# A change to a kernel

A Trainium2 kernel in raw Bass. Each change is traced through the code before it is run; then its result is given, and at the end why.

## The inputs

The reference program's inputs, by name, type and shape:

~~~text
x: float32 [512, 512]
src: int32 [16896]
dst: int32 [16896]
edge_type_2: int32 [16896]
L0_gnn_Wq: float32 [512, 512]
L0_gnn_bq: float32 [512]
L0_gnn_Wk: float32 [512, 512]
L0_gnn_bk: float32 [512]
L0_gnn_Wv: float32 [512, 512]
L0_gnn_bv: float32 [512]
L0_gnn_Wo: float32 [512, 512]
L0_gnn_bo: float32 [512]
L0_gnn_W1: float32 [512, 1024]
L0_gnn_b1: float32 [1024]
L0_gnn_W2: float32 [1024, 512]
L0_gnn_b2: float32 [512]
L0_gnn_g1: float32 [512]
L0_gnn_be1: float32 [512]
L0_gnn_g2: float32 [512]
L0_gnn_be2: float32 [512]
L1_gnn_lin_W: float32 [512, 512]
L1_gnn_lin_b: float32 [512]
L1_gnn_lin_a: float32 [512]
L1_gnn_conv_W1: float32 [2, 512, 512]
L1_gnn_conv_b1: float32 [2, 512]
L1_gnn_conv_a: float32 [2]
L1_gnn_conv_W2: float32 [2, 512, 512]
L1_gnn_conv_b2: float32 [2, 512]
L1_gnn_bn_gamma: float32 [2, 512]
L1_gnn_bn_beta: float32 [2, 512]
L2_gnn_W: float32 [512, 512]
L2_gnn_b: float32 [512]
L3_gnn_basis1: float32 [30, 512, 512]
L3_gnn_att1: float32 [2, 30]
L3_gnn_gate_w1: float32 [2, 512, 1]
L3_gnn_root1: float32 [512, 512]
L3_gnn_bias1: float32 [512]
L3_gnn_basis2: float32 [30, 512, 512]
L3_gnn_att2: float32 [2, 30]
L3_gnn_gate_w2: float32 [2, 512, 1]
L3_gnn_root2: float32 [512, 512]
L3_gnn_bias2: float32 [512]
~~~

## The kernel

This version passes the check below. Parts that the changes do not touch are left out, as marked.

~~~python
from contextlib import ExitStack
import concourse.bass as bass
import numpy as np
from concourse import mybir
F32 = mybir.dt.float32
F32R = mybir.dt.float32r
BF16 = mybir.dt.bfloat16
F16 = mybir.dt.float16
I32 = mybir.dt.int32
ALU = mybir.AluOpType
ACT = mybir.ActivationFunctionType
P = 128
N = 512
D = 512
C = D // P
HEADS = 8
HD = D // HEADS
EDGES = 16896
ECH = EDGES // P
LN_EPS = 1e-5
FIELDS = 2 * C
FBITS = 3
UNIT_BITS = FBITS * (FIELDS - 1)
TOO_MANY = 1.0e6
NEVER = -1.0e30
HOT = 16
FIRST_TILE, TILE_EVERY = 0, 16
TILE_LAG = 14
def act_hots(n):
    return n * 15 // 32
def on_act(n):
    return act_hots(n + 1) > act_hots(n)
assert EDGES % P == 0 and FBITS * FIELDS <= 24
BASES = 30
RELS = 2
KB = C * BASES
Q = RELS * C
COLT = 4
UNITS = P // COLT
BATCH = 4
BATCHES = UNITS // BATCH
SLOTS = 3
OWN_HEADS = 5
EARLY_UNITS = 8
EXTRAS = ((12, 13), (57, 58))
def in_extra(n):
    return any(n in pair for pair in EXTRAS)
RING_UNITS = [n for n in range(2 * UNITS) if not in_extra(n)]
STEP_UNITS = (1, 2, 3, 3, 3, 3, 3, 2)
ATTENTION_BATCHES = (EARLY_UNITS + sum(STEP_UNITS)) // BATCH + 1
WEIGHTS = ("q", "k", "v", "o", "f1a", "f1b", "f2a", "f2b", "lin",
           "c1_0", "c2_0", "c1_1", "c2_1", "gcn", "root1", "root2")
PLACE = {"q": 0, "k": 1, "v": 2, "o": 3, "f1a": "landing", "f1b": "hT", "f2a": "landing", "f2b": "hT", "lin": 3,
         "c1_0": 1, "c2_0": "hT", "c1_1": "landing", "c2_1": "hT", "gcn": "landing", "root1": 2,
         "root2": 3}
PARTS = {"f1a": (0, "k_psum", C), "f1b": (1, "o_psum", C), "f2a": ("f2a", "weight_parts", 2 * C),
         "f2b": ("f2b", "ff1_psum", C), "lin": (1, "ff1_psum", 2 * C),
         "c1_0": (0, "ff2_psum", C), "c2_0": (1, "lin_psum", C), "c1_1": (0, "c1_0_psum", C),
         "c2_1": (1, "c2_0_psum", C), "gcn": (0, "c1_1_psum", C), "root1": (None, "agg2_psum", C), "root2": (None, "root_psum", C)}
IN_PARTS = tuple(PARTS)
LAST_READ = {"f1a": ("q_psum", C), "f1b": ("v_psum", C), "f2a": ("weight_parts", C),
             "f2b": ("weight_parts", 2 * C), "c1_0": ("ff1_psum", C), "lin": ("ff1_psum", 2 * C),
             "c2_0": ("ff2_psum", C), "c1_1": ("ff2_psum", C),
             "c2_1": ("weight_parts", 7 * C), "gcn": ("weight_parts", 8 * C),
             "root1": ("x5", C), "root2": ("c2_1_psum", C)}
AGG2_BANKS = (0, 1, 4, 5)
T_ORDER = ("h1T", "ff1", "ff1_second", "hT2", "agg0", "agg1", "agg2")
ROWS = ("bv", "bo", "g1", "be1", "b2", "g2", "be2", "lin_b", "lin_a", "gcn_b", "bias1", "bias2")
RSLOTS = 5
COLS = {}
for _name, _n in (("bq", C), ("bk", C), ("b1", 2 * C), ("c1b", 2 * C), ("c2b", 2 * C), ("gam", 2 * C),
                  ("bet", 2 * C), ("gw1", RELS * C), ("gw2", RELS * C)):
    COLS[_name] = sum(n for _, n in COLS.values()), _n
NCOLS = sum(n for _, n in COLS.values())
def build(nc, x, src, dst, etype, weights, rows, cols, alphas, att, basis, scratch, out):
    with ExitStack() as ctx:
        def sb(name, shape, dt=F32):
            return ctx.enter_context(nc.sbuf_tensor(name, shape, dt))
        names = {}
        def sem(name):
            if name not in names:
                names[name] = ctx.enter_context(nc.semaphore(name))
            return names[name]
        bank = [ctx.enter_context(nc.psum_tensor(f"bank{i}", [P, N], F32)) for i in range(4)]
        sbank = ctx.enter_context(nc.psum_tensor("sbank", [P, HEADS, N // 2], F32))
        bank += [sbank[:, 2 * i:2 * i + 2, :].rearrange("p a n -> p (a n)") for i in range(4)]
        def places(*uses):
            made = []
            for use in uses[:-1]:
                with ExitStack() as early:
                    made += [early.enter_context(nc.sbuf_tensor(*t)) for t in use]
            return made + [ctx.enter_context(nc.sbuf_tensor(*t)) for t in uses[-1]]
# ... lines 93 to 102 left out
        gate_rows = hT
        vr, adjT, xT_hi, xT_lo = places(
            [("vr", [P, C, D], F32), ("adjT", [P, C, N], F32)],
            [("xT_hi", [P, C, D], F32R), ("xT_lo", [P, C, D], F32R)])
        s01, y0_hi, y0_lo = places(
            [("s01", [P, 2 * C, D], F32)],
            [("y0_hi", [P, C, D], F32R), ("y0_lo", [P, C, D], F32R)])
        s0, s1 = s01[:, 0:C, :], s01[:, C:2 * C, :]
        bring, w_hi, w_lo = places(
            [("bring", [P, BATCH, COLT, D], F32)],
            [("w_hi", [P, 2 * C, D], F32R), ("w_lo", [P, 2 * C, D], F32R)])
        stage, attw, _, landing, y1_hi, y1_lo = places(
            [("stage", [P, SLOTS, D], F32), ("attw", [P, 2, BATCH, 32], F32),
             ("unused2", [P, D - 2 * BATCH * 32], F32), ("landing", [P, C, D], F32)],
            [("y1_hi", [P, C, D], F32R), ("y1_lo", [P, C, D], F32R)])
        wring01, w0_hi, w0_lo = places(
# ... lines 119 to 154 left out
        digits = s01[:, :, :].bitcast(I32)
        def col(name, i=0, n=1):
            at = COLS[name][0]
            return colsb[:, at + i:at + i + n]
        gate_scratch = scratch[1, UNITS - BATCH, 0:2 * RELS, :]
        def row(name):
            return rring[:, ROWS.index(name) % RSLOTS, :]
        def weight(name):
            slot = PLACE[name]
            if slot in ("hT", "landing"):
                return (hT if slot == "hT" else landing)[:, :, :]
            return (wring01, wring23)[slot // 2][:, slot % 2, :, :]
        def stored(slot, groups):
            return sum(b % SLOTS == slot for b in range(groups)) * 16
        def weight_parts(name):
            if PARTS[name][0] is None:
                return root_hi, root_lo
            if name == "f2a":
                return xT_lo, y1_lo
            if name == "f2b":
                return w0_hi, hT_r
            return ((w0_hi, w0_lo), (w1_hi, w1_lo))[PARTS[name][0]]
        def need_row(eng, name):
            i = ROWS.index(name)
            eng.wait_ge(sem(f"row_slot{i % RSLOTS}_loaded"), 16 * (i // RSLOTS + 1))
        def need_weight(eng, name):
            place = [w for w in WEIGHTS if PLACE[w] == PLACE[name]]
            eng.wait_ge(sem(f"weight_{PLACE[name]}_loaded"), 16 * (place.index(name) + 1))
        def unit_bank(b):
            if b < EARLY_UNITS // BATCH:
                return bank[6 - b]
            return bank[(2 if b < ATTENTION_BATCHES else 6) + b % 2]
        def unit_place(n):
            if n in EXTRAS[0]:
                return weight("qk"[n - EXTRAS[0][0]])
            if n in EXTRAS[1]:
                return landing[:, :, :] if n == EXTRAS[1][0] else s0
            return bring[:, RING_UNITS.index(n) % BATCH, :, :]
        def wait_unit(pe, n):
            for i, pair in enumerate(EXTRAS):
                if n in pair:
                    pe.wait_ge(sem("extras_loaded"), 32 * (i + 1))
                    return
            r = RING_UNITS.index(n)
            pe.wait_ge(sem(f"basis{r % BATCH}_loaded"), 16 * (r // BATCH + 1))
        def v_bank(c):
            return 3 if c else 2
        def place_of(h):
            return 4 * (h // 4) + 2 * (h % 2) + h % 4 // 2
        def probs_of(it):
            return s01[:, (it % 2) * C:(it % 2 + 1) * C, :].rearrange("p c (a n) -> p (c a) n", a=2)
        def st(use, c, a, b=None):
            return stat[:, use, c, a:(a + 1 if b is None else b)]
        def norms(use, c):
            return 2 * C + 2 * c + use - 1 if use in (2, 3) else use * C + c + 1
        def blk(t, c):
            return slice(c * t, (c + 1) * t)
        with nc.Block() as block:
            @block.sync
            def _(sp):
                for c in (0, 2):
                    sp.dma_start(xr[:, c, :], x[:, c, :]).then_inc(sem(f"x{c}_loaded"), 16)
                sp.dma_start(colsb[:, :], cols).then_inc(sem("cols_loaded"), 16)
                sp.dma_start(alph[:, :], alphas.partition_broadcast(P)).then_inc(sem("cols_loaded"), 16)
                sp.wait_ge(sem("att_ready"), 1)
                basis_rows = basis.rearrange("n k j o -> (n k) j o")
                for layer in range(2):
                    for c in range(C):
                        for r in range(RELS):
                            q = r * C + c
                            sp.dma_start(attw[c * BASES:(c + 1) * BASES, layer, 0, q:q + 1],
                                         att[layer, r, :].rearrange("(b a) -> b a", a=1)).then_inc(
                                             sem("att_loaded"), 16)
                def load_unit(n, done):
                    rows = P if n + 1 < 2 * UNITS else KB
                    sp.dma_start(unit_place(n)[0:rows, :, :],
                                 basis_rows[n * KB:n * KB + rows, :, :]).then_inc(sem(done), 16)
                for n in range(2 * UNITS + 2 * BATCH):
                    if n < 2 * UNITS and not in_extra(n):
                        r = RING_UNITS.index(n)
                        if r >= BATCH:
                            sp.wait_ge(sem("basis_used"), RING_UNITS[r - BATCH] + 1)
                        load_unit(n, f"basis{r % BATCH}_loaded")
                    if n + 1 == EXTRAS[0][0]:
                        sp.wait_ge(sem("k_psum"), C)
                        for m in EXTRAS[0]:
                            load_unit(m, "extras_loaded")
                    elif n + 1 == EXTRAS[1][0]:
                        sp.wait_ge(sem("weight_parts"), (IN_PARTS.index("gcn") + 1) * C)
                        load_unit(EXTRAS[1][0], "extras_loaded")
                        sp.wait_ge(sem("c1_1"), C)
                        load_unit(EXTRAS[1][1], "extras_loaded")
                    if n % BATCH == BATCH - 1 and n >= 3 * BATCH - 1:
                        b = n // BATCH - 2
                        sp.wait_ge(sem("stage_ready"), b + 1)
                        layer, g = divmod(b, BATCHES)
                        if b == 2 * BATCHES - 1:
                            sp.wait_ge(sem("gate_rows"), 16 * 2 * RELS)
                        sp.dma_start(scratch[layer].rearrange("(j u) q o -> j u q o", j=COLT)[
                            :, g * BATCH:(g + 1) * BATCH, :, :].rearrange("j g q o -> j (g q) o"),
                            stage[:, b % SLOTS, :]).then_inc(sem(f"w_stored{b % SLOTS}"), 16)
                for c in range(C):
                    sp.wait_ge(sem("rel1_out_sum"), c + 1)
                    sp.dma_start(out[:, c, :], hr[:, c, :]).then_inc(sem("out_stored"), 16)
                sp.wait_ge(sem("out_stored"), 16 * C)
            @block.gpsimd
            def _(pool):
                pool.memset(eps[:, :], LN_EPS).then_inc(sem("small"), 1)
                pool.memset(zeros[:, :], 0.0).then_inc(sem("zeros"), 1)
                pool.memset(attw[:, :, :, :], 0.0).then_inc(sem("att_ready"), 1)
                pool.iota(iota[:, :], [[1, N]], base=0, channel_multiplier=0,
                          allow_small_or_imprecise_dtypes=True).then_inc(sem("iota"), 1)
                pool.memset(ones[:, :], 1.0).then_inc(sem("small"), 1)
                pool.memset(ident[:, :], 0.0).then_inc(sem("ident"), 1)
                pool.wait_ge(sem("ident"), 1)
                pool.affine_select(out=ident[:, :], in_=ident[:, :], compare_op=ALU.not_equal, fill=1.0,
                                   base=0, pattern=[[-1, P]], channel_multiplier=1).then_inc(sem("ident"), 1)
                for i in range(4):
                    pool.dma_start(weight(WEIGHTS[i]), weights[i]).then_inc(sem(f"weight_{i}_loaded"), 16)
                pool.wait_ge(sem("att_loaded"), 16 * 2 * Q)
                for g in range(1, BATCH):
                    pool.tensor_copy(attw[0:KB, :, g, blk(Q, g)], attw[0:KB, :, 0, 0:Q]).then_inc(
                        sem("att_ready"), 1)
                for i in range(RSLOTS):
                    pool.dma_start(row(ROWS[i]), rows[i, :].partition_broadcast(P)).then_inc(
                        sem(f"row_slot{i}_loaded"), 16)
                def load_weight(name):
                    i = WEIGHTS.index(name)
                    last, tiles = LAST_READ[name]
                    pool.wait_ge(sem(last), tiles)
                    pool.dma_start(weight(name), weights[i]).then_inc(sem(f"weight_{PLACE[name]}_loaded"), 16)
                def load_row(name, last):
                    i = ROWS.index(name)
                    pool.wait_ge(sem(last), C)
                    pool.dma_start(row(name), rows[i, :].partition_broadcast(P)).then_inc(
                        sem(f"row_slot{i % RSLOTS}_loaded"), 16)
                def load_w(layer):
                    for slot in range(SLOTS):
                        pool.wait_ge(sem(f"w_stored{slot}"), stored(slot, (layer + 1) * BATCHES))
                    if layer:
                        pool.wait_ge(sem("w_lo"), RELS)
                    else:
                        pool.wait_ge(sem("gcn_psum"), C)
                    pool.dma_start(qkw[:, :, :], scratch[layer]).then_inc(sem("w_loaded"), 16)
# ... lines 299 to 304 left out
                def scale_heads(it):
                    sc = probs_of(it)
                    pool.wait_ge(sem("row_inverse"), 2 * it + 2)
                    pool.tensor_tensor(sc[:, OWN_HEADS:, :], sc[:, OWN_HEADS:, :],
                                       row_sum[:, 1:2, :].to_broadcast([P, HEADS - OWN_HEADS, N // 2]),
                                       ALU.mult).then_inc(sem("pool_probs"), 1)
# ... lines 311 to 320 left out
                load_weight("f2b")
                load_row("gcn_b", "h1_plus_b2")
                for n in ("c1_0", "lin"):
                    load_weight(n)
                load_row("bias1", "x1")
                load_row("bias2", "x_plus")
                for n in ("c2_0", "c1_1", "c2_1", "gcn"):
                    load_weight(n)
                pool.wait_ge(sem("gate_rows_gathered"), 16 * 2 * RELS)
                pool.wait_ge(sem("weight_parts"), (IN_PARTS.index("c2_1") + 1) * C)
                for i in range(2 * RELS):
                    pool.dma_start(gate_rows[:, i, :], gate_scratch[i, :].partition_broadcast(P)).then_inc(
                        sem("gate_rows"), 16)
                load_weight("root1")
                load_w(0)
                load_weight("root2")
                load_w(1)
            @block.scalar
            def _(act):
                def root(use, c):
                    act.wait_ge(sem("var"), norms(use, c))
                    act.activation(st(use, c, 8), st(use, c, 7), ACT.Sqrt, bias=eps[:, :]).then_inc(sem("std"), 1)
                def relu_norm(use, c, done):
                    root(use, c)
                    act.wait_ge(sem(f"nbias{use}"), c + 1)
                    act.activation(hr[:, c, :], xr[:, c, :], ACT.Relu, scale=st(use, c, 9),
                                   bias=st(use, c, 10)).then_inc(sem(done), 1)
                def turn(done, dest, c, base=4, banks=2):
                    act.wait_ge(sem(done + "_psum"), c + 1)
                    act.copy(dest[:, :, blk(P, c)],
                             bank[base + c % banks][:, :].rearrange("p (f n) -> p f n", f=C)).then_inc(
                                 sem("T_hi" if done in T_ORDER else done), 1)
                def split_weight(name):
                    need_weight(act, name)
                    act.wait_ge(sem(PARTS[name][1]), PARTS[name][2])
                    if name == "f1a":
                        act.wait_ge(sem("basis_used"), EXTRAS[0][1] + 1)
                    for k in range(C):
                        act.copy(weight_parts(name)[0][:, k, :], weight(name)[:, k, :]).then_inc(
                            sem("weight_hi"), 1)
                def take(done, dest, c, bias=0.0, func=ACT.Identity, b=None):
                    act.wait_ge(sem(done + "_psum"), c + 1)
                    at = AGG2_BANKS[c] if done == "agg2" else c % C
                    act.activation(dest, bank[at][:, :], func, bias=bias).then_inc(
                        sem("T_hi" if done in T_ORDER else b or done), 1)
                unit = iter(range(2 * UNITS))
                def stage_units(n):
                    for u in (next(unit) for _ in range(n)):
                        if u % BATCH < BATCH - 1:
                            continue
                        b = u // BATCH
                        act.wait_ge(sem("basis_used"), u + 1)
                        if b >= SLOTS:
                            act.wait_ge(sem(f"w_stored{b % SLOTS}"), stored(b % SLOTS, b))
                        act.copy(stage[:, b % SLOTS, :], unit_bank(b)[:, :]).then_inc(
                            sem("stage_ready"), 1)
                def qk_take(t):
                    which, c = divmod(t, C)
                    if which == 0:
                        act.wait_ge(sem("never_bq8"), 2)
                        act.wait_ge(sem("q_psum"), c + 1)
                        act.activation(qT[:, c, :], bank[c][:, :], ACT.Identity, scale=HD ** -0.5,
                                       bias=bq8[:, c:c + 1]).then_inc(sem("q"), 1)
                    else:
                        take("k", kT[:, c, :], c, col("bk", c))
                def distances(i):
                    n = my_chunks[i]
                    if i >= 2:
                        act.wait_ge(sem("act_hot_ready"), i - 1)
                    act.activation(distance[:, i % 2, :], iota[:, 0:P], ACT.Abs, scale=-1.0,
                                   bias=dst_lo[:, n:n + 1]).then_inc(sem("distance"), 1)
                my_chunks = [n for n in range(ECH) if on_act(n)]
                for c in (1, 3):
# ... lines 394 to 398 left out
                def relu0(c):
                    act.wait_ge(sem("nbias0"), c + 1)
                    act.activation(hr[:, c, :], xr[:, c, :], ACT.Relu, scale=st(0, c, 9),
                                   bias=st(0, c, 10)).then_inc(sem("h0"), 1)
# ... lines 403 to 438 left out
                def exps(it):
                    for half in range(2):
                        act.wait_ge(sem("centred"), 2 * it + half + 1)
                        sc = probs_of(it)[:, 4 * half:4 * half + 4, :]
                        act.activation(sc, sc, ACT.Exp).then_inc(sem("exped"), 1)
                def invert(it):
                    act.wait_ge(sem("row_sum"), it + 1)
                    if it:
                        act.wait_ge(sem("probs"), it)
                        act.wait_ge(sem("pool_probs"), it)
                    act.activation(row_sum[:, 1, :], row_sum[:, 0, :], ACT.Ln).then_inc(sem("row_inverse"), 1)
                    act.wait_ge(sem("row_inverse"), 2 * it + 1)
                    act.activation(row_sum[:, 1, :], row_sum[:, 1, :], ACT.Exp, scale=-1.0).then_inc(
                        sem("row_inverse"), 1)
                def take_scores(it):
                    act.wait_ge(sem("scores_psum"), 4 * it + 2)
                    act.copy(softmax_tmp[:, :, :], sbank[:, 0:4, :]).then_inc(sem("scores"), 1)
                def take_ao(half_n):
                    act.wait_ge(sem("pv_used"), C * (half_n + 1))
                    for j in range(2):
                        act.copy(qT[:, 2 * j:2 * j + 2, blk(N // 2, half_n)],
                                 bank[j][:, :].rearrange("p (a n) -> p a n", a=2)).then_inc(sem("ao"), 1)
# ... lines 461 to 507 left out
                def batch_norm(l, c):
                    act.wait_ge(sem(f"bnb{l}"), c + 1)
                    act.activation(s1[:, c, :], s1[:, c, :], ACT.Relu, scale=st(4 + l, c, 10),
                                   bias=st(4 + l, c, 11)).then_inc(sem(f"bn{l}"), 1)
                def x3_hi(c):
                    act.wait_ge(sem("x3_psum"), c + 1)
                    act.copy(x_hi[:, :, blk(P, c)],
                             bank[4 + c % 2][:, :].rearrange("p (f n) -> p f n", f=C)).then_inc(sem("x3_hi"), 1)
# ... lines 516 to 521 left out
                for l in range(2):
                    for c in range(C):
                        take(f"c1_{l}", s0[:, c, :], c, col("c1b", l * C + c), b=f"c1_{l}_sum")
                    if l == 0:
                        stage_units(4)
                    split_weight("gcn" if l else "c1_1")
                    take(f"c2_{l}", s1[:, 0, :], 0, col("c2b", l * C))
                    take(f"c2_{l}", s1[:, 1, :], 1, col("c2b", l * C + 1))
# ... lines 530 to 536 left out
                    if l == 0:
# ... lines 538 to 550 left out
                        stage_units(2)
                    else:
                        root(5, 3)
                        batch_norm(1, 2)
# ... lines 555 to 571 left out
                def gates(layer):
                    act.wait_ge(sem("gates"), RELS * C * (layer + 1))
                    act.activation(gate[:, layer, :, :], gate_sum[:, layer, :, :], ACT.Sigmoid).then_inc(
                        sem("sigmoid"), 1)
                def rel_turn(layer, c):
                    act.wait_ge(sem(f"relT{layer}_psum"), c + 1)
                    turned = bank[4 + c % 2][:, :].rearrange("p (f n) -> p f n", f=C)
                    act.copy(xT_hi[:, :, blk(P, c)], turned).then_inc(sem("xT_hi"), 1)
                def Y_hi(layer, rel):
                    for c in range(C):
                        act.wait_ge(sem("sigmoid"), layer + 1)
                        act.wait_ge(sem("Y_psum"), (layer * RELS + rel) * C + c + 1)
                        act.activation(Y_parts[rel][0][:, c, :], bank[C + c][:, :], ACT.Copy,
                                       scale=gate[:, layer, c, rel:rel + 1]).then_inc(sem("Y_hi"), 1)
                def split_w(layer, rel):
                    if layer:
                        act.wait_ge(sem("Y_psum"), (rel + 1) * C)
                    else:
                        act.wait_ge(sem("basis_used"), 2 * UNITS)
                    act.wait_ge(sem("w_loaded"), 16 * (layer + 1))
                    act.copy(w_hi[:, blk(C, rel), :], qkw[:, blk(C, rel), :]).then_inc(sem("w_hi"), 1)
                act.wait_ge(sem("weight_parts"), (IN_PARTS.index("gcn") + 1) * C)
                def relu7(c):
                    act.wait_ge(sem("nbias7"), c + 1)
                    act.activation(hr[:, c, :], xr[:, c, :], ACT.Relu, scale=st(7, c, 9),
                                   bias=st(7, c, 10)).then_inc(sem("h_rel0"), 1)
# ... lines 598 to 626 left out
            def _(dve):
                steps = [0]
                def step(ins):
                    steps[0] += 1
                    ins.then_inc(sem("dve_step"), 1)
                    return steps[0]
                def after(n):
                    dve.wait_ge(sem("dve_step"), n)
                def one_hots(n):
                    if n >= HOT:
                        dve.wait_ge(sem("hot_used"), n - HOT + 1)
                    if not on_act(n):
                        dve.tensor_scalar(hot_d[:, n % HOT, :], iota[:, 0:P], dst_lo[:, n:n + 1],
                                          weight_f[:, n:n + 1], ALU.is_equal, ALU.mult).then_inc(
                                              sem("hot_ready"), 1)
                    dve.tensor_scalar(hot_s[:, n % HOT, :], iota[:, :], src_f[:, n:n + 1], None,
                                      ALU.is_equal).then_inc(sem("hot_ready"), 1)
                def norm_stats(use, t, c):
                    after(step(dve.bn_stats(st(use, c, 0, 6), t)))
                    norm_aggr(use, c)
                def norm_aggr(use, c):
                    dve.bn_aggr(st(use, c, 6, 8), st(use, c, 0, 6)).then_inc(sem("var"), 1)
                def rstd(use, c):
                    dve.wait_ge(sem("std"), norms(use, c))
                    after(step(dve.reciprocal(st(use, c, 9), st(use, c, 8))))
                def nbias(use, c):
                    rstd(use, c)
                    dve.tensor_scalar(st(use, c, 10), st(use, c, 6), st(use, c, 9), -1.0, ALU.mult,
                                      ALU.mult).then_inc(sem(f"nbias{use}"), 1)
                def take_v(c):
                    if c == 0:
                        need_row(dve, "bv")
                    dve.wait_ge(sem("v_psum"), c + 1)
                    dve.tensor_tensor(vr[:, c, :], bank[v_bank(c)][:, :], row("bv"), ALU.add).then_inc(sem("v"), 1)
                for c in range(C):
                    dve.wait_ge(sem(f"x{c}_loaded"), 16)
# ... lines 663 to 689 left out
                def plus_bo(c):
                    if c == 0:
                        need_row(dve, "bo")
                    dve.wait_ge(sem("hT0_psum"), c + 1)
                    dve.tensor_tensor(hr[:, c, :], hr[:, c, :], row("bo"), ALU.add).then_inc(sem("h_plus_bo"), 1)
# ... lines 695 to 709 left out
                def digit(f):
                    dve.tensor_scalar(digits[:, f, :], packed, FBITS * (FIELDS - 1 - f), 2 ** FBITS - 1,
                                      ALU.logical_shift_right, ALU.bitwise_and).then_inc(sem("digits"), 1)
                def find_no_edge(a, b, c, done):
                    dve.scalar_tensor_tensor(no_edge[:, c, :], a, 0.0, b, ALU.is_equal, ALU.is_gt).then_inc(
                        sem(done), 1)
# ... lines 716 to 732 left out
                NH = N // 2
                tmp = softmax_tmp
                def find_max():
                    after(step(dve.tensor_tensor(tmp[:, :, :], tmp[:, :, :], sbank[:, 4:8, :], ALU.max)))
                    after(step(dve.tensor_tensor(tmp[:, 0:2, :], tmp[:, 0:2, :], tmp[:, 2:4, :], ALU.max)))
                    after(step(dve.tensor_tensor(tmp[:, 0, :], tmp[:, 0, :], tmp[:, 1, :], ALU.max)))
# ... lines 739 to 746 left out
                with dve.If(fits < 1):
                    slow_d = s0[:, 0, 0:N // 2].bitcast(BF16)
                    slow_s = s0[:, 1, 0:N // 2].bitcast(BF16)
                    dst_f, rel_f = field, dst_lo
                    dve.tensor_copy(dst_f, edge_i[:, 1, :]).then_inc(sem("slow_step"), 1)
# ... lines 752 to 779 left out
                def split_weight(name, ks=range(C)):
                    hi, lo = weight_parts(name)
                    i = IN_PARTS.index(name)
                    for k in ks:
                        dve.wait_ge(sem("weight_hi"), i * C + k + 1)
                        dve.tensor_tensor(lo[:, k, :], weight(name)[:, k, :], hi[:, k, :].bitcast(F32),
                                          ALU.subtract).then_inc(sem("weight_parts"), 1)
                def T_lo(done, c, base=4, banks=2):
                    dve.wait_ge(sem("T_hi"), T_ORDER.index(done) * C + c + 1)
                    if done in ("h1T", "hT2"):
                        dve.tensor_tensor(hT_lo[:, :, blk(P, c)],
                                          bank[base + c % banks][:, :].rearrange("p (f n) -> p f n", f=C),
                                          hT_hi[:, :, blk(P, c)].bitcast(F32), ALU.subtract).then_inc(sem(done), 1)
                    else:
                        at = C + c if done == "agg0" else AGG2_BANKS[c] if done == "agg2" else c
                        dve.tensor_tensor(hT_lo[:, c, :], bank[at][:, :], hT_hi[:, c, :].bitcast(F32),
                                          ALU.subtract).then_inc(sem(done), 1)
                def centre(it):
                    sc = probs_of(it)
                    if it >= 2:
                        dve.wait_ge(sem("pv_used"), it - 1)
                    for half in range(2):
                        heads = slice(4 * half, 4 * half + 4)
                        dve.tensor_tensor(sc[:, heads, :], sbank[:, heads, :],
                                          tmp[:, 0:1, :].to_broadcast([P, 4, NH]), ALU.subtract).then_inc(
                                              sem("centred"), 1)
# ... lines 806 to 808 left out
                for it in range(2 * C):
# ... lines 810 to 825 left out
                    dve.wait_ge(sem("row_inverse"), 2 * it + 2)
                    heads = OWN_HEADS if it < 2 * C - 1 else HEADS
                    own = sc[:, 0:heads, :]
                    dve.tensor_tensor(own, own, row_sum[:, 1:2, :].to_broadcast([P, heads, NH]),
# ... lines 830 to 832 left out
                def affine_norm(use, t, c, g, be, dest, done):
                    dve.wait_ge(sem("var"), norms(use, c))
                    step(dve.scalar_tensor_tensor(t, t, st(use, c, 6), row(g), ALU.subtract, ALU.mult))
                    rstd(use, c)
                    dve.scalar_tensor_tensor(dest, t, st(use, c, 9), be, ALU.mult, ALU.add).then_inc(sem(done), 1)
                for n in ("g1", "be1", "b2", "g2"):
                    need_row(dve, n)
                for c in range(C):
                    dve.wait_ge(sem("o_psum"), c + 1)
                    dve.wait_ge(sem("h_plus_bo"), c + 1)
                    after(step(dve.tensor_tensor(vr[:, c, :], bank[C + c][:, :], hr[:, c, :], ALU.add)))
                    norm_stats(1, vr[:, c, :], c)
                    affine_norm(1, vr[:, c, :], c, "g1", row("be1"), vr[:, c, :], "h1")
                for c in range(C):
                    T_lo("h1T", c, 0, C)
                split_weight("f1b")
                split_weight("f2a")
                def ff1_parts(t):
                    dve.wait_ge(sem("T_hi"), T_ORDER.index("ff1") * C + t + 1)
                    dve.tensor_tensor(ff1_lo[t // C][:, t % C, :], s01[:, t, :],
                                      ff1_hi[t // C][:, t % C, :].bitcast(F32), ALU.subtract).then_inc(sem("ff1"), 1)
                need_row(dve, "be2")
                for c in range(C):
                    ff1_parts(c)
                    dve.wait_ge(sem("h1T_psum"), c + 1)
                    dve.tensor_tensor(vr[:, c, :], vr[:, c, :], row("b2"), ALU.add).then_inc(sem("h1_plus_b2"), 1)
                    dve.wait_ge(sem("h0"), c + 1)
                    dve.tensor_tensor(xr[:, c, :], xr[:, c, :], row("be2"), ALU.add).then_inc(sem("x_plus"), 1)
# ... lines 861 to 871 left out
                def split(x, c, done):
                    after(step(dve.tensor_copy(x_hi[:, c, :], x[:, c, :])))
                    dve.tensor_tensor(x_lo[:, c, :], x[:, c, :], x_hi[:, c, :].bitcast(F32),
                                      ALU.subtract).then_inc(sem(done), 1)
                split_weight("lin")
                for c in range(C):
# ... lines 878 to 881 left out
                    dve.wait_ge(sem("h1_plus_b2"), c + 1)
                    after(step(dve.tensor_tensor(hr[:, c, :], bank[c][:, :], vr[:, c, :], ALU.add)))
                    norm_stats(2, hr[:, c, :], c)
                    dve.wait_ge(sem("x_plus"), c + 1)
# ... lines 886 to 891 left out
                for c in range(C):
# ... lines 893 to 895 left out
                    after(step(dve.tensor_tensor(s1[:, c, :], bank[c][:, :], row("lin_b"), ALU.add)))
                    after(step(dve.scalar_tensor_tensor(s0[:, c, :], s1[:, c, :], 0.0, row("lin_a"),
                                                        ALU.min, ALU.mult)))
                    after(step(dve.scalar_tensor_tensor(vr[:, c, :], s1[:, c, :], 0.0, s0[:, c, :], ALU.max,
                                                        ALU.add)))
                    split(vr, c, "x2")
                split_weight("c1_0")
                for c in range(C):
                    T_lo("agg0", c)
                split_weight("c2_0")
                def batch_stats(l, c):
                    dve.wait_ge(sem(f"c2_{l}"), c + 1)
                    norm_stats(4 + l, s1[:, c, :], c)
                    dve.wait_ge(sem("var"), norms(4 + l, c))
                    step(dve.tensor_scalar(st(4 + l, c, 6), st(4 + l, c, 6), -1.0, None, ALU.mult))
                def batch_scale(l, c):
                    rstd(4 + l, c)
                    after(step(dve.tensor_scalar(st(4 + l, c, 10), st(4 + l, c, 9), col("gam", l * C + c), None,
                                                 ALU.mult)))
                    dve.scalar_tensor_tensor(st(4 + l, c, 11), st(4 + l, c, 6), st(4 + l, c, 10),
                                             col("bet", l * C + c), ALU.mult, ALU.add).then_inc(sem(f"bnb{l}"), 1)
                def x3_lo(c):
                    dve.wait_ge(sem("x3_hi"), c + 1)
                    dve.tensor_tensor(x_lo[:, :, blk(P, c)], bank[4 + c % 2][:, :].rearrange("p (f n) -> p f n", f=C),
                                      x_hi[:, :, blk(P, c)].bitcast(F32), ALU.subtract).then_inc(sem("x3"), 1)
                for l in range(2):
                    for c in range(C):
                        dve.wait_ge(sem(f"c1_{l}_sum"), c + 1)
                        after(step(dve.tensor_scalar(vr[:, c, :], s0[:, c, :], 0.0, alph[:, l:l + 1], ALU.min,
                                                     ALU.mult)))
                        after(step(dve.scalar_tensor_tensor(vr[:, c, :], s0[:, c, :], 0.0, vr[:, c, :], ALU.max,
                                                            ALU.add)))
                        split(vr, c, f"c1_{l}")
                    batch_stats(l, 0)
                    batch_stats(l, 1)
# ... lines 931 to 968 left out
                need_row(dve, "gcn_b")
                split_weight("gcn")
                for c in range(C):
                    T_lo("agg2", c)
                split_weight("root1")
                def xT_lo_part(layer, c):
                    dve.wait_ge(sem("xT_hi"), layer * C + c + 1)
                    dve.tensor_tensor(xT_lo[:, :, blk(P, c)],
                                      bank[4 + c % 2][:, :].rearrange("p (f n) -> p f n", f=C),
                                      xT_hi[:, :, blk(P, c)].bitcast(F32), ALU.subtract).then_inc(sem("xT"), 1)
                for c in range(C):
                    dve.wait_ge(sem("gcn_psum"), c + 1)
                    n = step(dve.scalar_tensor_tensor(s0[:, c, :], bank[c][:, :], gcn_s[:, c, 2:3], row("gcn_b"),
                                                      ALU.mult, ALU.add))
                    if c:
# ... lines 984 to 986 left out
                    after(n)
                    after(step(dve.scalar_tensor_tensor(s1[:, c, :], s0[:, c, :], 0.01, s0[:, c, :], ALU.mult,
                                                        ALU.max)))
                    dve.wait_ge(sem("h_gcn"), c + 1)
# ... lines 991 to 998 left out
                def gates(layer):
                    for rel in range(RELS):
                        dve.wait_ge(sem("gate_rows"), 16 * 2 * RELS)
                        for c in range(C):
                            dve.wait_ge(sem("h_rel0" if layer == 0 else "rel0_out"), c + 1)
                            dve.wait_ge(sem("gates"), layer * RELS * C + rel * C + c)
                            dve.scalar_tensor_tensor(s0[:, c, :], hr[:, c, :], 1.0, gate_rows[:, layer * RELS + rel, :],
                                                     ALU.mult, ALU.mult,
                                                     accum_out=gate_sum[:, layer, c, rel:rel + 1]).then_inc(
                                                         sem("gates"), 1)
                def Y_lo(layer, rel):
                    hi, lo = Y_parts[rel]
                    for c in range(C):
                        dve.wait_ge(sem("Y_hi"), (layer * RELS + rel) * C + c + 1)
                        dve.scalar_tensor_tensor(lo[:, c, :], bank[C + c][:, :], gate[:, layer, c, rel:rel + 1],
                                                 hi[:, c, :].bitcast(F32), ALU.mult, ALU.subtract).then_inc(
                                                     sem(f"Y{rel}"), 1)
                def split_w(layer, rel):
                    dve.wait_ge(sem("w_hi"), layer * RELS + rel + 1)
                    dve.tensor_tensor(w_lo[:, blk(C, rel), :], qkw[:, blk(C, rel), :],
                                      w_hi[:, blk(C, rel), :].bitcast(F32), ALU.subtract).then_inc(
                                          sem("w_lo"), 1)
# ... lines 1021 to 1051 left out
            def _(pe):
                def turn(src, c, ready, done, free=None, base=4, banks=2):
                    pe.wait_ge(sem(ready), c + 1)
                    if c >= banks and not done.startswith("relT"):
                        pe.wait_ge(sem(done), c - 1)
                    elif free:
                        pe.wait_ge(sem(free), C)
                    for f in range(C):
                        mm = pe.transpose(bank[base + c % banks][:, blk(P, f)], src[:, c, blk(P, f)], ident[:, :])
                    mm.then_inc(sem(done + "_psum"), 1)
                unit = iter(range(2 * UNITS))
                def units(n):
                    for u in (next(unit) for _ in range(n)):
# ... lines 1065 to 1074 left out
                        for j in range(COLT):
                            mm = pe.matmul(unit_bank(b)[32 * j:32 * j + 32, :], attw[0:KB, u // UNITS, g, :],
                                           unit_place(u)[0:KB, j, :], start=(g == 0), stop=(g == BATCH - 1),
                                           tile_position=(0, 32 * j), skip_group_check=True)
                        mm.then_inc(sem("basis_used"), 1)
                IN_PAIRS = [(c, k) for k in range(C) for c in (0, 1)] + [(c, k) for c in (2, 3) for k in range(C)]
                BY_TILE = [(c, k) for c in range(C) for k in range(C)]
                ALL_BANKS = [(c, k) for k in range(C) for c in range(C)]
                def parts_tile(a, b, c, k, t_major):
                    for i, j in ((0, 0), (0, 1), (1, 0)):
                        lhs, rhs = (b[j], a[i]) if t_major else (a[i], b[j])
                        mm = pe.matmul(bank[c][:, :], lhs[:, k, blk(P, c)], rhs[:, k, :],
                                       start=(k == 0 and i == j), stop=(k == C - 1 and i == 1))
                    return mm
                def need_parts(wname):
                    pe.wait_ge(sem("weight_parts"), (IN_PARTS.index(wname) + 1) * C)
                def parts_stage(wname, x, ready, done, order=None, t_major=True, taken=None):
                    need_parts(wname)
                    seen = 0
                    for c, k in order or IN_PAIRS:
# ... lines 1095 to 1098 left out
                        if taken and k == 0:
                            pe.wait_ge(sem("T_hi"), T_ORDER.index(taken) * C + c + 1)
                        mm = parts_tile(x, weight_parts(wname), c, k, t_major)
                        if k == C - 1:
                            mm.then_inc(sem(done), 1)
                hT_parts, x_parts = (hT_hi, hT_lo), (x_hi, x_lo)
                def aggregate(ready, done, order=IN_PAIRS, cs=range(C), banks=range(C), staged=0):
                    def both(dt, counts):
                        seen = 0
                        for c, k in order:
                            if c not in cs:
                                continue
                            need = (max(k, c) if order is IN_PAIRS else k) + 1
                            if ready and need > seen:
                                seen = need
# ... lines 1114 to 1125 left out
                def count(n):
                    pe.wait_ge(sem("hot_ready"), 2 * (n + 1) - act_hots(n + 1))
                    if on_act(n):
                        pe.wait_ge(sem("act_hot_ready"), act_hots(n + 1))
                    pe.matmul(bank[7][:, :], hot_d[:, n % HOT, :], hot_s[:, n % HOT, :], start=(n == 0),
                              stop=(n == ECH - 1)).then_inc(sem("hot_used"), 1)
                def qkv_tile(t):
# ... lines 1133 to 1138 left out
                    elif which:
                        pe.wait_ge(*((sem("v"), c) if c >= 2 else (sem("k"), C)))
                    at = v_bank(c) if which == 2 else c
                    for k in range(C):
                        a, b = ((w[:, k, blk(P, c)], hT[:, k, :]) if which < 2 else
                                (hT[:, k, blk(P, c)], w[:, k, :]))
                        mm = pe.matmul(bank[at][:, :], a, b, start=(k == 0), stop=(k == C - 1))
                    mm.then_inc(sem("qkv"[which] + "_psum"), 1)
                first, every = FIRST_TILE, TILE_EVERY
                def keep_clock(n, to=bank[7]):
                    for _ in range(n):
                        pe.matmul(to[:, :], zeros[:, 0:P], zeros[:, :], start=True, stop=True)
# ... lines 1151 to 1158 left out
                for n in range(ECH):
# ... lines 1160 to 1163 left out
                    if at == 0 and t < 2 * C:
                        qkv_tile(t)
                        if t:
                            units(2 if t == 2 * C - 1 else 1)
                NH = N // 2
                pe.wait_ge(sem("cols_loaded"), 32)
# ... lines 1170 to 1182 left out
                def exclude(it, pair, done):
                    half_n, m = divmod(it, C)
                    for q in (2 * pair, 2 * pair + 1):
                        pe.matmul(sbank[:, 2 * q:2 * q + 2, :], never[:, :],
                                  no_edge[:, m:m + 1, blk(NH, half_n)].to_broadcast([P, 2, NH]), start=False,
                                  stop=True, skip_group_check=True).then_inc(sem(done), 1)
                def attend(it):
# ... lines 1190 to 1196 left out
                    for h in range(HEADS):
                        at = HD * (h % 2)
                        mm = pe.matmul(bank[h // 4][at:at + HD, blk(NH, h // 2 % 2)], vr[:, m, blk(HD, h)],
                                       sc[:, place_of(h), :], start=(m == 0 and h // 2 % 2 == 0),
                                       stop=(m == C - 1),
# ... lines 1202 to 1219 left out
                with pe.If(fits < 1):
                    slow_d = s0[:, 0, 0:N // 2].bitcast(BF16)
                    slow_s = s0[:, 1, 0:N // 2].bitcast(BF16)
                    pe.wait_ge(sem("scores"), 1)
                    pe.wait_ge(sem("slow_step"), 1)
# ... lines 1225 to 1242 left out
                def project(c):
                    pe.wait_ge(sem("ao"), 2 if c < 2 else 4)
                    if c == 0:
                        need_weight(pe, "o")
                    if c < 2:
                        pe.wait_ge(sem("centred"), 4 * C - 1)
                    for k in range(C):
                        mm = pe.matmul(bank[C + c][:, :], qT[:, k, blk(P, c)], weight("o")[:, k, :], start=(k == 0),
                                       stop=(k == C - 1))
                    mm.then_inc(sem("o_psum"), 1)
# ... lines 1253 to 1272 left out
                for c in range(C):
                    if c == C - 1:
                        pe.wait_ge(sem("stage_ready"), ATTENTION_BATCHES)
                    turn(vr, c, "h1", "h1T", "ao", base=0, banks=C)
                units(2)
                pe.wait_ge(sem("h1T"), C)
# ... lines 1279 to 1281 left out
                for c in range(C):
                    for k in range(2 * C):
                        if c == C - 1 and k in (C // 2, 2 * C - 2):
                            turn(hr, k // C, "h2", "hT2")
                        need_parts("f2a" if k < C else "f2b")
                        pe.wait_ge(sem("ff1"), max(k + 1, C + c + 1))
                        for i, j in ((0, 0), (0, 1), (1, 0)):
# ... lines 1289 to 1294 left out
                def lin_tile(c):
                    pe.wait_ge(sem("hT2"), c + 1)
                    pe.wait_ge(sem("x1"), c + 1)
                    for k in range(C):
                        mm = parts_tile(hT_parts, weight_parts("lin"), c, k, False)
                    mm.then_inc(sem("lin_psum"), 1)
# ... lines 1301 to 1316 left out
                def aggregate_column(c):
                    pe.wait_ge(sem("x3"), c + 1)
                    aggregate(None, "agg1_psum", order=BY_TILE, cs=(c,))
# ... lines 1320 to 1348 left out
                def rel_root(layer, c):
                    need_parts(f"root{layer + 1}")
                    pe.wait_ge(sem("xT"), layer * C + c + 1)
                    for k in range(C):
                        for i, j in ((0, 0), (0, 1), (1, 0)):
                            mm = pe.matmul(bank[c][:, :], (xT_hi, xT_lo)[i][:, k, blk(P, c)],
                                           (root_hi, root_lo)[j][:, k, :], start=(k == 0 and i == j), stop=False)
                    mm.then_inc(sem("root_psum"), 1)
# ... lines 1357 to 1370 left out
                    def both(dt, counts):
                        for c in cs:
                            for k in range(C):
                                for i, y in enumerate(Y_parts[rel]):
                                    mm = pe.matmul(bank[c][:, :], counts[:, k, blk(P, c)], y[:, k, :].bitcast(dt),
                                                   start=False, stop=(rel == RELS - 1 and k == C - 1 and i == 1))
                            if rel == RELS - 1:
                                mm.then_inc(sem("rel_psum"), 1)
# ... lines 1379 to 1384 left out
                def turn_rel(layer, ready, c):
                    if c >= 2:
                        pe.wait_ge(sem("xT"), layer * C + c - 1)
                    turn(hr, c, ready, f"relT{layer}")
# ... lines 1389 to 1416 left out
def _chunked(w):
    return np.ascontiguousarray(w.reshape(C, P, -1).transpose(1, 0, 2))
def kernel(**inputs):
# ... lines 1420 to 1446 left out
    args = [nc.dram_tensor(f"in_{k}", a.shape, mybir.dt.from_np(a.dtype), kind="ExternalInput").ap()
            for k, a in arrays.items()]
    scratch = nc.dram_tensor("w_scratch", (2, P, Q, D), F32, kind="Internal").ap()
    out = nc.dram_tensor("out_0", (P, C, D), F32, kind="ExternalOutput").ap()
# ... lines 1451 to 1454 left out
~~~

## The check

Each version is built for the chip and then run in the instruction-level simulator with its race detector on. The run must end, and the outputs must be finite and agree with the reference within bounds. A version can fail by a data race, a semaphore race, a deadlock, NaN or inf, wrong values, a read of memory that it has not written, or a refusal by the build. The simulator fills memory that was never written with NaN and refuses most reads of bytes that still belong to an earlier tile.

## Change 1, to the kernel above

~~~diff
--- before.py
+++ after.py
@@ -42,7 +42,7 @@
 SLOTS = 3
 OWN_HEADS = 5
 EARLY_UNITS = 8
-EXTRAS = ((12, 13), (57, 58))
+EXTRAS = ((200, 201), (57, 58))
 def in_extra(n):
     return any(n in pair for pair in EXTRAS)
 RING_UNITS = [n for n in range(2 * UNITS) if not in_extra(n)]
@@ -354,7 +354,7 @@
                     need_weight(act, name)
                     act.wait_ge(sem(PARTS[name][1]), PARTS[name][2])
                     if name == "f1a":
-                        act.wait_ge(sem("basis_used"), EXTRAS[0][1] + 1)
+                        act.wait_ge(sem("basis_used"), 14)
                     for k in range(C):
                         act.copy(weight_parts(name)[0][:, k, :], weight(name)[:, k, :]).then_inc(
                             sem("weight_hi"), 1)
~~~

### Trace

1. Hunk one: `EXTRAS[0]` changes from (12, 13) to (200, 201). This touches `in_extra`, `RING_UNITS`, `unit_place`, `wait_unit`, the SP load loop, the `bring` slots, semaphores `basis0..3_loaded` and `extras_loaded`, and the weight places "q" and "k". Hunk two: ACT's wait before splitting "f1a" becomes the literal 14 on `basis_used`.

2. Hunk two: the old value was `EXTRAS[0][1] + 1` = 13 + 1 = 14, so the number is unchanged. PE increments `basis_used` once per unit, 64 times in all, so 14 remains reachable if units 0 to 13 run.

3. `RING_UNITS` filters `range(2 * UNITS)`, with UNITS = 128 // 4 = 32, so n runs 0..63. Before, four units were left out, making 60 entries; now only 57 and 58 are, making 62. Units 12 and 13 become r = 12 and 13, slots 0 and 1 of `bring`. Unit 56 is r = 56, unit 59 is r = 57, unit 63 is r = 61 in slot 1. All slots stay below BATCH = 4.

4. Can the ring overwrite a unit still being read? First trips: r = 0..3 load with no wait. At r = 4, SP waits `basis_used` >= 1, and unit 0 was the slot's last user. At r = 12, it waits for `RING_UNITS[8] + 1` = 9, so unit 8 has been read from slot 0. At unit 59, r = 57, it waits for `RING_UNITS[53] + 1` = 54. At r = 61, it waits for `RING_UNITS[57] + 1` = 60, which covers unit 59. Each reload follows the matmuls of its predecessor.

5. Do loaded counts match? `wait_unit` uses `16 * (r // BATCH + 1)`: unit 12 needs `basis0_loaded` >= 64. Slot 0 has then been loaded for r = 0, 4, 8, 12, which is 64. There is one semaphore per slot, and a slot's next load waits for its reader, so two loads of a slot never share a count in flight.

6. Is ordering lost with the first extras block? With `n + 1 == EXTRAS[0][0]` never true, SP drops `wait_ge(sem("k_psum"), C)`. That wait protected the q and k weights from being overwritten by extras, and those writes are gone too. ACT's "f1a" split writes `w0_hi`, gated by `PARTS` as `k_psum` >= 4. The `bring` loads never relied on `k_psum`, since they began at n = 0. No exposed write appears here.

7. Does moving unit 12 behind the n = 11 store jam SP early? At n = 11 SP stores b = 0 after `stage_ready` >= 1, which needs `basis_used` >= 4 only. Units 0..11 are loaded by then. At n = 15 the store of b = 1 needs units up to 7. Loads therefore run ahead of the store waits, and no circle forms at this place.

8. Who raises `extras_loaded`? SP only: the first branch would issue two `load_unit(m, "extras_loaded")`, each adding 16, and it requires n + 1 == 200. The loop is `range(2 * UNITS + 2 * BATCH)`, n = 0..71, so it never fires. The second branch fires at n = 56, issuing unit 57 and, after `c1_1`, unit 58. The total over the kernel is 2 × 16 = 32.

9. Who waits on it? `wait_unit` does `pe.wait_ge(sem("extras_loaded"), 32 * (i + 1))`. For n = 57 the match is i = 1, since enumerate still counts the dead pair at i = 0, so the threshold is 64. Before the change the two branches gave 32 + 32 = 64. Now the count stops at 32 and no printed line adds more. The call of `wait_unit` falls in the partly left-out `units`; its `pe` argument and the printed matmul on `unit_place(u)` place it ahead of unit 57.

10. Consequence: PE holds at unit 57, so `basis_used` stays at 57. ACT's staging of batch 14 needs `basis_used` >= 60, and `act.wait_ge(sem("basis_used"), 2 * UNITS)` needs 64. SP loads unit 61 (r = 59) only after `basis_used` >= `RING_UNITS[55] + 1` = 56, but unit 63 needs 60, so SP stops as well. Pool's `load_w(1)` and the output stores wait behind these.

11. Weighing: the ring for units 12 and 13 is sound, and the literal 14 is equal to the old value. The unmet threshold of 64 against a total of 32 holds on every schedule, and nothing found fails before it. The forecast is a hang, with PE waiting for ever before unit 57.

Verdict before the run: it deadlocks (chance of passing: 3 in 100).

### Result

The version deadlocked.

~~~text
DeadlockException: Deadlock detected!
simulate(): machine quiescent with 50 timeline(s) still parked — deadlock:
  core 0 I-1097: parked on SemWait { wait: SyncWait { sync_type: semaphore, id: 109, ant_name: Some("basis_used"), wait_mode: sem_ge_imm, wait_value: Some(60), wait_reg: None }, receive_overhead_ns: 4 }
  core 0 I-222: parked on SemWait { wait: SyncWait { sync_type: semaphore, id: 109, ant_name: Some("basis_used"), wait_mode: sem_ge_imm, wait_value: Some(60), wait_reg: None }, receive_overhead_ns: 0 }
  core 0 I-2479: parked on SemWait { wait: SyncWait { sync_type: semaphore, id: 182, ant_name: Some("T_hi"), wait_mode: sem_ge_imm, wait_value: Some(25), wait_reg: None }, receive_overhead_ns: 7 }
  core 0 I-328: parked on SemWait { wait: SyncWait { sync_type: semaphore, id: 149, ant_name: Some("gcn_psum"), wait_mode: sem_ge_imm, wait_value: Some(4), wait_reg: None }, receive_overhead_ns: 8 }
[cut]
~~~

## Trying a fix

Step 9 found this fault: in `wait_unit` the dead pair still counts, so PE asks 64 of `extras_loaded` against 32. The cut message shows its wake: two waits for `basis_used` at 60, likely ACT's batch 14 and SP's unit 63, plus `T_hi` 25 and `gcn_psum` 4. The threshold must count only the live pair.

~~~diff
--- before.py
+++ after.py
@@ -194,5 +194,5 @@
             for i, pair in enumerate(EXTRAS):
                 if n in pair:
-                    pe.wait_ge(sem("extras_loaded"), 32 * (i + 1))
+                    pe.wait_ge(sem("extras_loaded"), 32 * i)
                     return
             r = RING_UNITS.index(n)
~~~

For units 57 and 58, `i` is 1, so PE now waits for 32, exactly the sum of both loads and still their full completion. No unit matches `i` = 0. Unit 59 still reloads after `basis_used` >= 54, as before the change. Units 12 and 13 now load behind the store of batch 0, which needs only early units. The remaining risk is a left-out line that relies on `EXTRAS[0]` or on the old ring phase. Chance of passing: 91 in 100.

The patched version passed the check.

The pass confirms that 32 was the only count missing; the patched version was not run on a chip. The patch cures the fault and keeps units 12 and 13 in `bring`, with no order added. `32 * i` holds only while pair 0 stays out of range: with (12, 13) back, unit 12 would wait for 0. Dropping the dead pair, with its uses in `unit_place` and SP's loop, is the other place to mend.

## Why change 1 failed

A wait for at least a count ends only if the increments that have arrived and those that can still arrive together reach that count. The rule comes from the code's arithmetic. Before the change, `EXTRAS[0]` = (12, 13) gave the first 32 and units 57 and 58 the second, so a threshold taken from the pair's position was right. The Trainium skill's page on debugging hangs names an unsatisfiable semaphore wait as a cause of hangs, so a chip would hang too (not run).

The trace in hindsight. Steps 8 and 9 decided it, and step 10 foretold the stalls at 60. The call of `wait_unit` lies in the left-out part of `units`, as step 9 said. The patched version passes with only the threshold changed, which bears step 9 out. It also ran the `bring` reuse of steps 4 and 5 and did without the `k_psum` wait of step 6, and the race detector reported nothing there. The deadlock alone had not settled all of that reuse: SP stopped before loading unit 63.

To carry over. When an entry of a table of special units is disabled by an index outside the loop, compare each cumulative threshold computed from the entry's position, such as `32 * (i + 1)`, with the increments that the remaining entries still give.
